# A change to a kernel

A Trainium2 kernel in raw Bass. Each change is traced through the code before it is run; then its result is given, and at the end why.

## The inputs

From the reference program:

~~~python
kernel_name = 'mk_adj_resnorm_d4_adj_r2_aa1e63'
~~~

The reference program's inputs, by name, type and shape:

~~~text
x: float32 [2048, 256]
adj: float32 [2048, 2048]
L0_gnn_W: float32 [8, 256, 32]
L0_gnn_b: float32 [8, 32]
L1_gnn_W: float32 [256, 1024]
L1_gnn_a: float32 [4, 512, 1]
L2_gnn_W1: float32 [512, 256]
L2_gnn_b1: float32 [256]
L2_gnn_W2: float32 [512, 256]
L2_gnn_b2: float32 [256]
L3_gnn_W: float32 [256, 256]
~~~

## The kernel

This version passes the check below. Parts that the changes do not touch are left out, as marked.

~~~python
import math
from contextlib import ExitStack
import concourse.bass as bass
from concourse import mybir
def graph_stack(nc, x_in, xt_in, adj_in, w0_in, b0_in, w1_in, a_in, w2a_in, b1_in, w2b_in, b2_in, w3_in, out):
    F32, F16, BF16 = mybir.dt.float32, mybir.dt.float16, mybir.dt.bfloat16
    ALU, ACT, AX = mybir.AluOpType, mybir.ActivationFunctionType, mybir.AxisListType
    P = 128
    N, D = x_in.shape
    T = N // P
    H, A2 = a_in.shape[0], a_in.shape[1]
    K2 = D // P
    R = 4
    CH = 2 * R * P
    BANKS = CH // P
    SLOTS = 4
    GROUPS = (N // CH) * H
    STEPS = GROUPS * T
    PW = D + 2
    WS = 64.0
    LCAP = 6 * math.log(2.0)
    SLOPE = 0.01
    EPS = 1e-5
    AHEAD = 3
    WARM = 28
    FRONT = 192
    POOL_LOWS = 6
    NL = 16
    LW = N // (NL // 2)
    JH = T // 2
    FIRST_LOADS = (0, 2, 1, 3)
    ctx = ExitStack()
    with ctx:
        def sb(name, shape, dt):
            return ctx.enter_context(nc.sbuf_tensor(name, shape, dt))
        def sem(name):
            return ctx.enter_context(nc.semaphore(name))
        adj = sb("adj", [P, T, N], BF16)
        x = sb("x", [P, T, D], F32)
        arena = sb("arena", [P, 2 * T * H * PW // 2], F32)
        w0 = sb("w0", [P, 2, K2, D], F16)
# ... lines 42 to 83 left out
        ps = ctx.enter_context(nc.psum_tensor("ps", [P, 8, 512], F32))
        s_dram = nc.dram_tensor("s_scratch", [H, N], F32, kind="Internal").ap()
        def part(base, words, dt, text, **kw):
            v = base[:, words[0]:words[1]]
            if dt is not F32:
                v = v.bitcast(dt)
            return v.rearrange(text, **kw) if text else v
        LOW = D + 8
        PSET = T * (LOW + D) // 2
# ... lines 93 to 95 left out
        STAGES = 4
        SW = JH * LW
# ... lines 98 to 103 left out
        VW = T * H * PW // 2
        val = [part(arena, (s * VW, (s + 1) * VW), F16, "p (t h f) -> p t h f", t=T, h=H) for s in range(2)]
        a_flat = ring_a[:, :, :].rearrange("p a c -> p (a c)")
        xs = part(a_flat, (0, R * D), F16, "p (s q f) -> p s q f", s=R, q=2)
        w0f = part(a_flat, (R * D, R * D + K2 * D), F32, "p (k f) -> p k f", k=K2)
        w3f = part(a_flat, (R * D + K2 * D, R * D + 2 * K2 * D), F32, "p (k f) -> p k f", k=K2)
        r_flat = rho[:, :, :].rearrange("p a c -> p (a c)")
        w2af = part(r_flat, (0, 4 * D), F32, "p (s k f) -> p k s f", s=2, k=K2)
        w2bf = part(r_flat, (4 * D, 8 * D), F32, "p (s k f) -> p k s f", s=2, k=K2)
        SROWS = H * T
        srow = r_flat[0:SROWS, 0:P]
        prod = part(a_flat, (2 * CH, 2 * CH + H * D), F32, "p (h f) -> p h f", h=H)
        xg = part(y[:, :, :].rearrange("p a f -> p (a f)"), (0, BANKS * D), F16, "p (s q f) -> p s q f", s=BANKS, q=2)
        sd_bank = ps[:, 7, 0:2 * H * T].rearrange("p (t c) -> p t c", t=T)
        xt = ring_hl[:, :, :, :].rearrange("p a b c -> p (a b c)").rearrange("p (t c) -> p t c", t=T)
        ld_x = [sem(f"ld_x{i}") for i in range(R)]
        ld_xt = [sem(f"ld_xt{i}") for i in range(R + 1)]
        ld_adj = [sem(f"ld_adj{i}") for i in range(STAGES)]
        ld_w0, ld_w3, ld_w1, ld_w2a, ld_w2b, ld_a, ld_b, ld_b12 = (sem(n) for n in (
            "ld_w0", "ld_w3", "ld_w1", "ld_w2a", "ld_w2b", "ld_a", "ld_b", "ld_b12"))
        s_cast, s_cast_act = sem("s_cast"), sem("s_cast_act")
        s_id0, s_id, s_one, s_nh = sem("s_id0"), sem("s_id"), sem("s_one"), sem("s_nh")
        s_wh, s_wl = sem("s_wh"), sem("s_wl")
        s_prod, s_wa, s_wah, s_was = sem("s_prod"), sem("s_wa"), sem("s_wah"), sem("s_was")
        s_xb = sem("s_xb")
        s_hi, s_lo = sem("s_hi"), sem("s_lo")
        s_warm = sem("s_warm")
        s_tc = [sem(f"s_tc{i}") for i in range(2)]
        s_accp, s_sump, s_vp = sem("s_accp"), sem("s_sump"), sem("s_vp")
        s_w, s_ph, s_c = sem("s_w"), sem("s_ph"), sem("s_c")
        s_acc, s_sum = sem("s_acc"), sem("s_sum")
        s_deg, s_degp, s_dis, s_disw = sem("s_deg"), sem("s_degp"), sem("s_dis"), sem("s_disw")
        s_u, s_v, s_h = sem("s_u"), sem("s_v"), sem("s_h")
        s_stat, s_aggr, s_ve, s_rstd, s_norm = (sem(n) for n in ("s_stat", "s_aggr", "s_ve", "s_rstd", "s_norm"))
        s_dmx, s_dmb, s_bias, s_shift, s_gam, s_ones = (sem(n) for n in (
# ... lines 139 to 149 left out
        s_out = sem("s_out")
        def tiles(eng, lo, hi, body):
            t = lo
            while t % R and t < hi:
                body(t, t % R)
                t += 1
            if hi - t > R:
                with eng.Fori(t // R, hi // R) as r:
                    for u in range(R):
                        body(r * R + u, u)
            else:
                for u in range(t, hi):
                    body(u, u % R)
        def groups(eng, body, after):
            body(0, 0, 0)
            with eng.Fori(0, H - 1) as c:
                body(c * 2 + 1, c, 1)
                body(c * 2 + 2, c + 1, 0)
            body(GROUPS - 1, H - 1, 1)
            after(GROUPS - 1)
        CHUNKS = [(0, 1), (1, 2)] + [(t, t + 2) for t in range(2, T, 2)]
        def xt_loaded(t):
            return ld_xt[t // R + 1 if t else 0], 16
        def cast_done(n):
            if n < STAGES:
                return s_cast, FIRST_LOADS.index(n) + 1
            return s_cast_act, n + 1 - STAGES
        def cast_of(n):
            src = stage[:, n % STAGES, :].rearrange("p (j w) -> p j w", j=JH)
            return adj[:, (n % 2) * JH:(n % 2 + 1) * JH, (n // 2) * LW:(n // 2 + 1) * LW], src
        PLACES = {3: {5: [0], 6: [1, 2], 7: [3, 4], 8: [5, 6], **{t: [t - 2] for t in range(9, T)}},
                  4: {6: [0], 7: [1], 8: [2, 3], 9: [4], 10: [5], 11: [6, 7], 12: [8], 13: [9], 14: [10, 11], 15: [12]}}
        TAKES = {3: {5: [0], 6: [1, 2], 7: [3, 4], 8: [5, 6], **{t: [t - 2] for t in range(9, T)}},
                 4: {4: [0], 5: [1], 6: [2, 3], 7: [4], 9: [5], 10: [6, 7], 11: [8], 12: [9], 14: [10, 11], 15: [12]}}
        LEFT = {3: T - 2, 4: T - 3}
        TURN_OVER = T - 1
        def turned(k, t):
            return s_tc[t % 2], 16 * ((k - 1) * T // 2 + t // 2 + 1)
        def prep_bank(k, u):
            return ps[:, 4 + u, :]
        at = bass.ds
        block = ctx.enter_context(nc.Block())
        @block.sync
        def _(sp):
# ... lines 194 to 197 left out
                sp.dma_start(xts[:, first:(r + 1) * R, :], xt_in[:, first:(r + 1) * R, :]).then_inc(ld_xt[r + 1], 16)
            adj_n = adj_in.rearrange("c h p w -> (c h) p w")
            def load_adj(n):
                if n >= STAGES:
                    sp.wait_ge(*cast_done(n - STAGES))
                sp.dma_start(stage[:, n % STAGES, :], adj_n[n]).then_inc(ld_adj[n % STAGES], 16)
            for n in FIRST_LOADS:
                load_adj(n)
            sp.dma_start(bias0, b0_in.rearrange("(a n) -> a n", a=1).partition_broadcast(P)).then_inc(ld_b, 16)
            for r in range(R):
                sp.dma_start(x[:, r * R:(r + 1) * R, :], xr[:, r * R:(r + 1) * R, :]).then_inc(ld_x[r], 16)
            for n in range(STAGES, 2 * STAGES + 2):
                load_adj(n)
            sp.wait_ge(s_lo, T)
            sp.dma_start(w1f, w1_in.rearrange("(k p) (h f) -> p k h f", p=P, h=H)).then_inc(ld_w1, 16)
            sp.dma_start(abc.rearrange("p h s f -> p (h s f)"),
                         a_in.rearrange("h f a -> a (h f)").partition_broadcast(P)).then_inc(ld_a, 16)
            for n in range(2 * STAGES + 2, NL - 2):
                load_adj(n)
            sp.dma_start(part(r_flat, (0, 4 * D), F32, "p (c f) -> p c f", c=4),
                         w2a_in.rearrange("(c p) f -> p c f", p=P)).then_inc(ld_w2a, 16)
            sp.dma_start(part(r_flat, (4 * D, 8 * D), F32, "p (c f) -> p c f", c=4),
                         w2b_in.rearrange("(c p) f -> p c f", p=P)).then_inc(ld_w2b, 16)
            sp.dma_start(w3f, w3_in.rearrange("(k p) f -> p k f", p=P)).then_inc(ld_w3, 16)
            for n in range(NL - 2, NL):
                load_adj(n)
            for t in range(T):
                if t >= 2:
                    sp.wait_ge(*turned(1, t - 2))
                sp.wait_ge(s_lo, T + t + 1)
                sp.dma_start_transpose(xt[:, t, :].rearrange("p (c i) -> p c i", c=2 * K2),
                                       xg[:, t % BANKS, :, :].rearrange("p q f -> p (q f)")).then_inc(s_tc[t % 2], 16)
            sp.wait_ge(s_cap, 1)
            sp.dma_start(s_dram.rearrange("h (t p) -> (h t) p", p=P), srow).then_inc(s_srow, 16)
            sp.wait_ge(s_srow, 16)
            def load_rho(h, q):
                sp.dma_start(rho[:, q, :], s_dram[at(h, 1), q * CH:(q + 1) * CH].partition_broadcast(P))\
                  .then_inc(ld_rho[q], 16)
# ... lines 236 to 241 left out
            for k in (2, 3, 4):
                if k > 2:
                    sp.wait_ge(s_w, k * T)
                for t in range(T):
                    if t >= 2:
                        sp.wait_ge(*turned(k, t - 2))
                    if k == 2 and t % R == 0:
                        if t // R < SLOTS - 1:
                            sp.wait_ge(s_mm, (GROUPS - 1) * (T - 1) + T - SLOTS + t // R + 1)
                        else:
                            sp.wait_ge(s_z, GROUPS * BANKS)
                    sp.wait_ge(s_lo, k * T + t + 1)
                    sp.dma_start_transpose(xt[:, t, :].rearrange("p (c i) -> p c i", c=2 * K2),
                                           xs[:, t % R, :, :].rearrange("p q f -> p (q f)")).then_inc(s_tc[t % 2], 16)
            def store(t, u):
                sp.wait_ge(s_norm, t + (3 * T + 1))
                sp.dma_start(out.rearrange("(t p) d -> t p d", p=P)[at(t, 1)].rearrange("a p d -> p (a d)"),
                             x[:, at(t, 1), :].rearrange("p a d -> p (a d)")).then_inc(s_out, 16)
            tiles(sp, 0, T, store)
            sp.wait_ge(s_out, 16 * T)
        LAST_BANKS = [*range(R, BANKS), *range(R)]
        prep_w = {0: w0, 2: w2a, 3: w2b, 4: w3}
        def tile_of(buf, t):
            return buf[:, at(t, 1), :].rearrange("p a f -> p (a f)")
        @block.scalar
        def _(act):
            act.dma_start(w0f, w0_in.rearrange("(k p) h e -> p k (h e)", p=P)).then_inc(ld_w0, 16)
            def w0_hi():
                act.wait_ge(ld_w0, 16)
                nc.scalar.activation(w0[:, 0, :, :], w0f, ACT.Copy, scale=WS).then_inc(s_wh, 1)
            def split_hi(k, t, u, src, ready):
                ready(act)
                if k == 2 and t >= R:
                    act.wait_ge(*turned(2, t - R))
                nc.scalar.activation(xs[:, u, 0, :], tile_of(src, t), ACT.Copy).then_inc(s_hi, 1)
            def take_p(k, t, u):
                act.wait_ge(s_w, t + (k * T + 1))
                b = prep_bank(k, u)
                dst = pset[k % 2][:, at(t, 1), 0:D].rearrange("p a f -> p (a f)")
                src = b[:, D:2 * D] if k in (2, 3) else b[:, 0:D]
                if k == 4:
                    nc.scalar.activation(tile_of(own, t), src, ACT.Copy, scale=dis2w[:, at(t, 1)])
                nc.scalar.activation(dst, src, ACT.Copy, scale=disw[:, at(t, 1)] if k == 4 else 1 / WS)\
                  .then_inc(s_ph, 1)
            def joint(k, src, ready):
                for t in range(AHEAD, T + AHEAD + 1):
                    if t < T:
                        split_hi(k, t, t % R, src, lambda e: ready(e, t))
                    if t - AHEAD > 0:
                        take_p(k, t - AHEAD - 1, (t - AHEAD - 1) % R)
            def w1_hi(kk):
                act.wait_ge(ld_w1, 16)
                ins = nc.scalar.activation(w1[:, 0, kk, :], w1ff[:, kk, :], ACT.Copy, scale=WS)
                if kk == K2 - 1:
                    ins.then_inc(s_wh, 1)
            def turned_hi(lo, hi):
                act.wait_ge(*xt_loaded(lo))
                nc.scalar.activation(xt[:, lo:hi, 0:D], xts[:, lo:hi, :], ACT.Copy).then_inc(s_hi, hi - lo)
            turned_hi(*CHUNKS[0])
            w0_hi()
            turned_hi(*CHUNKS[1])
            turned_hi(*CHUNKS[2])
            taken = 0
            for n in range(3, len(CHUNKS)):
                turned_hi(*CHUNKS[n])
                while taken < 2 * n - 4:
                    take_p(0, taken, taken % R)
                    taken += 1
            for t in range(taken, T):
                take_p(0, t, t % R)
            for n, bi in enumerate((b1_in, b2_in)):
                act.dma_start(b12[:, n, :], bi.rearrange("(a n) -> a n", a=1).partition_broadcast(P)).then_inc(ld_b12, 16)
            def cast_n(n):
                act.wait_ge(ld_adj[n % STAGES], (n // STAGES + 1) * 16)
                nc.scalar.activation(*cast_of(n), ACT.Copy).then_inc(s_cast_act, 1)
            def w2_hi():
                for buf, src, s in ((w2a, w2af, ld_w2a), (w2b, w2bf, ld_w2b)):
                    act.wait_ge(s, 16)
                    nc.scalar.activation(buf[:, 0, :, :].rearrange("p k (s f) -> p k s f", s=2), src, ACT.Copy,
                                         scale=WS).then_inc(s_wh, 1)
            def w3_hi():
                act.wait_ge(ld_w3, 16)
                nc.scalar.activation(w3[:, 0, :, :], w3f, ACT.Copy, scale=WS).then_inc(s_wh, 1)
            def was_hi():
                act.wait_ge(s_wa, 4 * K2)
                nc.scalar.activation(was[:, 0], wa[:, :, :, :], ACT.Copy, scale=WS).then_inc(s_wah, 1)
            def gat_hi(t):
                act.wait_ge(s_norm, t + 1)
                if t >= BANKS:
                    act.wait_ge(*turned(1, t - BANKS))
                nc.scalar.activation(xg[:, t % BANKS, 0, :], x[:, t, :], ACT.Copy).then_inc(s_hi, 1)
            for n in range(STAGES, 2 * STAGES + 2):
                cast_n(n)
            CAST = cast_n
            behind = {0: [(w1_hi, 0), (w1_hi, 1)], 1: [(CAST, 10)], 2: [(CAST, 11)], 3: [(CAST, 12)], 4: [(CAST, 13)],
                      5: [(w2_hi,)], 6: [(CAST, 14)], 7: [(CAST, 15)], 8: [(w3_hi,)], 13: [(was_hi,)]}
            for t in range(T):
                gat_hi(t)
                for step, *n in behind.get(t, []):
                    step(*n)
            def rho_exp(h, q):
                act.wait_ge(ld_rho[q], (h + 1) * 16)
                nc.scalar.activation(rho[:, q, :], rho[:, q, :], ACT.Exp, scale=-(1 - SLOPE),
                                     bias=capv[:, :]).then_inc(s_rx, 1)
            def value_hi(t, u):
                for half in range(2):
                    act.wait_ge(s_ht, t * 2 + (half + 1))
                    nc.scalar.activation(
                        val[0][:, at(t, 1), 2 * half:2 * half + 2, 0:D].rearrange("p a h f -> p (a h) f"),
                        ps[:, 2 * u + half, :].rearrange("p (h f) -> p h f", h=2), ACT.Copy, scale=1 / WS)\
                      .then_inc(s_yh, 1)
            for t in range(R - 1):
                value_hi(t, t)
            act.wait_ge(s_turn, 1)
            act.wait_ge(s_wl, 4)
            nc.scalar.activation(srow, ps[0:SROWS, 7, 0:P], ACT.Copy).then_inc(s_sr, 1)
            tiles(act, R - 1, T - 2 * R, value_hi)
            act.wait_ge(s_wl, 5)
            act.wait_ge(s_bias, 2)
            for h in range(H):
# ... lines 362 to 364 left out
            def exp_adj(p, h, q, jt):
                if not (isinstance(p, int) and p == 0 and jt < SLOTS):
                    act.wait_ge(s_al, p * T + (jt + 1 - SLOTS))
                act.wait_ge(s_shift, H)
                nc.scalar.activation(ring_a[:, jt % SLOTS, :], adj[:, jt, q * CH:(q + 1) * CH], ACT.Exp,
                                     bias=shift[:, at(h, 1), jt]).then_inc(s_e, 1)
            def att_hi(p, jt):
                act.wait_ge(s_a, p * T + (jt + 1))
                if jt > 3:
                    act.wait_ge(s_mm, p * (T - 1) + (jt - 3))
                elif isinstance(p, int) and p == 0:
                    act.wait_ge(s_ht, 2 * R * (jt + 1))
                elif jt == 3:
                    act.wait_ge(s_z, p * BANKS)
                else:
                    act.wait_ge(s_mm, p * (T - 1) + (jt - 2))
                nc.scalar.activation(ring_hl[:, jt % SLOTS, 0], ring_a[:, jt % SLOTS], ACT.Copy).then_inc(s_ah, 1)
            ahead = {T - 8: [(exp_adj, (0, 0, 0, 0)), (exp_adj, (0, 0, 0, 1))], T - 6: [(att_hi, (0, 0))],
                     T - 5: [(exp_adj, (0, 0, 0, 2))], T - 4: [(att_hi, (0, 1))], T - 3: [(exp_adj, (0, 0, 0, 3))],
# ... lines 384 to 388 left out
            def scale_attention(p):
                for b in range(BANKS):
                    act.wait_ge(s_rd, p * BANKS + (b + 1))
                    nc.scalar.activation(y[:, b, :], ps[:, b, 0:D], ACT.Copy, scale=rden[:, b:b + 1]).then_inc(s_ev, 1)
            def group(p, h, q):
                first = isinstance(p, int) and p == 0
                for jt in range(T):
# ... lines 396 to 406 left out
                    if jt == 8 and not (isinstance(p, int) and p == GROUPS - 1):
                        rho_exp(h + q, 1 - q)
                    if jt == T - 1 and isinstance(p, int) and p == GROUPS - 1:
                        act.wait_ge(s_al, STEPS - SLOTS + 1)
                        for t in range(AHEAD):
                            split_hi(2, t, t, x, lambda e: e.wait_ge(s_norm, t + (T + 1)))
            groups(act, group, lambda p: att_hi(p, T - 1))
            joint(2, x, lambda e, t: e.wait_ge(s_norm, t + (T + 1)))
            for k in (3, 4):
                tiles(act, 0, T, lambda t, u: take_p(k, t, u))
        @block.tensor
        def _(pe):
            TERMS = [(0, 0), (0, 1), (1, 0)]
            def project(k, t, u):
                if k == 0 and isinstance(t, int) and t == 0:
                    pe.wait_ge(s_wl, 1)
                if k > 0:
                    pe.wait_ge(*turned(k, t))
                else:
                    pe.wait_ge(s_lo, t + 1)
                if k == 2 and t < R:
                    pe.wait_ge(s_ev, BANKS * (GROUPS - 1) + 1 + t)
                elif k > 1 or (k == 0 and t >= R):
                    pe.wait_ge(s_c, t + (k * T + 1 - R))
                xtt = tile_of(xt, t)
                bank = prep_bank(k, u)
                def xpart(a, kk):
                    return xtt[:, (a * K2 + kk) * P:(a * K2 + kk + 1) * P]
                steps = [(a, b, kk) for kk in range(K2) for a, b in TERMS]
                if k == 1:
                    for n, (a, b, kk) in enumerate(steps):
                        ins = nc.tensor.matmul(sd_bank[:, t, :], xpart(a, kk),
                                               was[:, b, kk, :, :].rearrange("p s h -> p (s h)"),
                                               start=(n == 0), stop=(n == len(steps) - 1))
                    ins.then_inc(s_w, 1)
                    return
                w = prep_w[k]
                width = w.shape[3]
                for n, (a, b, kk) in enumerate(steps):
                    ins = nc.tensor.matmul(bank[:, 0:width], xpart(a, kk), w[:, b, kk, :],
                                           start=(n == 0), stop=(n == len(steps) - 1))
                ins.then_inc(s_w, 1)
            def agg_step(a, k, it, bank, j, done):
                width = D + 1 if a == 0 else D
                pp = pset[k % 2]
                lhs = adj[:, j, at(it * P, P)]
                nc.tensor.matmul(ps[:, bank, 0:width], lhs, pp[:, j, 0:width], start=(j == 0), stop=False)
                ins = nc.tensor.matmul(ps[:, bank, 0:D], lhs, pp[:, j, LOW:LOW + D], start=False, stop=(j == T - 1))
                if done:
                    ins.then_inc(s_acc, 1)
            def group0(a, k, js):
                if 0 in js and len(js) > 1:
                    order = [(j, it) for it in range(R) for j in js]
                else:
                    order = [(j, it) for j in js for it in range(R)]
                for n, (j, it) in enumerate(order):
                    if n < len(js) or it == 0:
                        pe.wait_ge(s_c, k * T + j + 1)
                    if j == 0 and a > 0:
                        pe.wait_ge(s_sum, (a - 1) * T + T - R + it + 1)
                    agg_step(a, k, it, it, j, j == T - 1)
            def joint(k, a, due, ready=lambda j: None):
                j = 0
                for t in range(T):
                    project(k, t, t % R)
                    while j < due(t):
                        ready(j)
                        group0(a, k, [j])
                        j += 1
                while j < T:
                    ready(j)
                    group0(a, k, [j])
                    j += 1
            def last_tile():
                pe.wait_ge(s_sum, 4 * T - R)
                for b, lo, hi, done in ((R - 1, 0, FRONT, s_accp), (R, FRONT, D, s_acc)):
                    for j in range(T):
                        lhs = adj[:, j, (T - 1) * P:T * P]
                        for half, first in ((0, j == 0), (1, False)):
                            ins = nc.tensor.matmul(ps[:, b, lo:hi], lhs,
                                                   pset[0][:, j, LOW * half + lo:LOW * half + hi],
                                                   start=first, stop=(half == 1 and j == T - 1))
                    ins.then_inc(done, 1)
            def rest(a, knext, ready):
                k = (0, 2, 3, 4)[a]
                def one(t, u):
                    pe.wait_ge(s_sum, t + (a * T - R + 1))
                    for j in range(T):
                        if j % JH == 0:
                            ready(t, u, j // JH)
                        for n in PLACES[knext].get(t, []) if knext in PLACES and j == T - 2 else []:
                            project(knext, n, n % R)
                        agg_step(a, k, t, u, j, j == T - 1)
                one(R, 0)
                if knext in PLACES:
                    for t in range(R + 1, T):
                        one(t, t % R)
                else:
                    tiles(pe, R + 1, T if a < 3 else T - R, one)
                if a == 3:
                    for t in range(T - R, T - 1):
                        one(t, t % R)
                    last_tile()
            def tail(k, a):
                group0(a, k, range(0, 5))
                for n, t in enumerate(range(LEFT[k], T)):
                    project(k, t, t % R)
                    group0(a, k, range(5 + 4 * n, 9 + 4 * n if t < T - 1 else T))
            pe.wait_ge(s_warm, 1)
            for _ in range(WARM):
                nc.tensor.matmul(ps[:, 0, 0:P], warm, warm, start=True, stop=True)
            def columns_cast(j):
                if j == 0:
                    pe.wait_ge(s_one, 1)
                if j % JH == 0:
                    pe.wait_ge(*cast_done(STAGES // 2 + j // JH))
            joint(0, 0, lambda t: max(2 * (t + 3 - T), 0), columns_cast)
            def cast_ready(t, u, half):
                pe.wait_ge(s_cast_act, t + (half + 1 - u % 2 - STAGES))
            rest(0, None, cast_ready)
            def values_half(t, u, half):
                xtt = tile_of(xt, t)
                if not (isinstance(t, int) and t < R):
                    pe.wait_ge(s_yl, t * 2 + (half + 1 - 2 * R))
                steps = [(a, b, kk) for kk in range(K2) for a, b in TERMS]
                for n, (a, b, kk) in enumerate(steps):
                    ins = nc.tensor.matmul(ps[:, 2 * u + half, :], xtt[:, (a * K2 + kk) * P:(a * K2 + kk + 1) * P],
                                           w1[:, b, kk, half * 512:(half + 1) * 512],
                                           start=(n == 0), stop=(n == len(steps) - 1))
                ins.then_inc(s_ht, 1)
            def values(t, u):
                for half in range(2):
                    values_half(t, u, half)
            pe.wait_ge(s_wl, 2)
            pe.wait_ge(s_was, 1)
            shares = [range(0, 3), range(3, 6), range(6, 9), range(9, 11), range(11, 13), range(13, 15)]
# ... lines 543 to 585 left out
            group(GROUPS - 1, H - 1, 1)
            pe.wait_ge(s_wl, 5)
            def attention_read(j):
                if j == 0:
                    pe.wait_ge(s_ev, BANKS * GROUPS)
# ... lines 591 to 597 left out
        def _(dve):
            def cast_n(n):
                dve.wait_ge(ld_adj[n % STAGES], (n // STAGES + 1) * 16)
                nc.vector.tensor_copy(*cast_of(n)).then_inc(s_cast, 1)
            def split_lo(k, t, u, src):
                dve.wait_ge(s_hi, t + (k * T + 1))
                nc.vector.tensor_sub(xs[:, u, 1, :], tile_of(src, t), xs[:, u, 0, :]).then_inc(s_lo, 1)
            def take(k, t, u):
                b = prep_bank(k, u)
                dve.wait_ge(s_ph, t + ((k - (k > 1)) * T + 1))
                hi = pset[k % 2][:, at(t, 1), 0:D].rearrange("p a f -> p (a f)")
                lo = pset[k % 2][:, at(t, 1), LOW:LOW + D].rearrange("p a f -> p (a f)")
                ot = tile_of(own, t)
                if k in (2, 3):
                    nc.vector.scalar_tensor_tensor(ot, b[:, 0:D], 1 / WS, b12[:, k - 2, :],
                                                   op0=ALU.mult, op1=ALU.add)
                src = b[:, D:2 * D] if k in (2, 3) else b[:, 0:D]
                nc.vector.scalar_tensor_tensor(lo, src, disw[:, at(t, 1)] if k == 4 else 1 / WS, hi,
                                               op0=ALU.mult, op1=ALU.subtract).then_inc(s_c, 1)
            def hold(s, value):
                dve.wait_ge(s, value)
                nc.vector.memset(held[:, :], 0.0)
            def statistics(l, slot):
                nc.vector.bn_stats(stat[:, slot, :], x[:, l - T, :]).then_inc(s_stat, 1)
                hold(s_stat, l + 1)
                nc.vector.bn_aggr(mv[:, slot, :], stat[:, slot, :]).then_inc(s_aggr, 1)
            def normalise(l, slot, xt_, src):
                dve.wait_ge(s_rstd, l + 1)
                nc.vector.tensor_scalar(xt_, src, mv[:, slot, 0:1], rstd[:, slot:slot + 1],
                                        ALU.subtract, ALU.mult).then_inc(s_norm, 1)
            def stages(a, k, t, u):
                q, l = t + a * T, t + (a - 2) * T
                acc, xt_, ot, ht_, tot = ps[:, u, 0:D], tile_of(x, t), tile_of(own, t), tile_of(hid, t), total[:, u, :]
                def first():
                    if a == 0:
                        dve.wait_ge(s_xb, t + 1)
                    dve.wait_ge(s_acc, q + 1)
                    if a == 0:
                        nc.vector.tensor_copy(deg[:, at(t, 1)], ps[:, u, D:D + 1]).then_inc(s_deg, 1)
                        nc.vector.tensor_tensor(tot, acc, xt_, ALU.add).then_inc(s_sum, 1)
                    elif a == 3:
                        nc.vector.scalar_tensor_tensor(ot, acc, dis[:, at(t, 1)], ot, op0=ALU.mult, op1=ALU.add)\
                          .then_inc(s_sum, 1)
                    else:
                        nc.vector.tensor_tensor(ht_ if a == 1 else ot, acc, ot, ALU.add).then_inc(s_sum, 1)
                def relu():
                    dve.wait_ge(s_sum, q + 1)
                    if a == 1:
                        nc.vector.tensor_scalar(ht_, ht_, 0.0, None, ALU.max).then_inc(s_h, 1)
                    elif a == 2:
                        nc.vector.scalar_tensor_tensor(ot, ot, 0.0, ht_, op0=ALU.max, op1=ALU.add).then_inc(s_u, 1)
                def residual():
                    if a == 2:
                        dve.wait_ge(s_u, t + 1)
                    else:
                        dve.wait_ge(s_sum, q + 1)
                    nc.vector.scalar_tensor_tensor(tot, ot, 0.0, xt_, op0=ALU.max, op1=ALU.add).then_inc(s_v, 1)
                def stats():
                    if a == 0:
                        dve.wait_ge(s_sum, q + 1)
                    else:
                        dve.wait_ge(s_v, l + 1)
                    nc.vector.bn_stats(stat[:, u, :], tot).then_inc(s_stat, 1)
                def aggregate_stats():
                    hold(s_stat, q + 1)
                    nc.vector.bn_aggr(mv[:, u, :], stat[:, u, :]).then_inc(s_aggr, 1)
                out_ = [first]
                if a in (1, 2):
                    out_.append(relu)
                if a > 1:
                    out_.append(residual)
                if a != 1:
                    out_ += [stats, aggregate_stats]
                late_ = [lambda: normalise(q, u, xt_, tot)] if a != 1 else []
                def split():
                    if t < R:
                        dve.wait_ge(*turned(k - 1, t + T - R))
                    else:
                        dve.wait_ge(*turned(k, t - R))
                    if a == 1:
                        dve.wait_ge(s_h, t + 1)
                        nc.vector.tensor_scalar(xs[:, u, 0, :], ht_, 0.0, None, ALU.max).then_inc(s_hi, 1)
                    else:
                        nc.vector.tensor_scalar(xs[:, u, 0, :], tot, mv[:, u, 0:1], rstd[:, u:u + 1],
                                                ALU.subtract, ALU.mult).then_inc(s_hi, 1)
                if k in (3, 4):
                    late_.append(split)
                return out_, late_
# ... lines 686 to 700 left out
            def last_sums():
# ... lines 702 to 704 left out
                for n, (lo, hi) in enumerate(((0, FRONT), (FRONT, D))):
# ... lines 706 to 708 left out
                    nc.vector.scalar_tensor_tensor(ot, ps[:, u + n, lo:hi], dis[:, t:t + 1], ot,
                                                   op0=ALU.mult, op1=ALU.add).then_inc(s_s, 1)
                    dve.wait_ge(s_s, (1, 4 * T)[n])
                    nc.vector.scalar_tensor_tensor(tot, ot, 0.0, x[:, t, lo:hi], op0=ALU.max, op1=ALU.add)\
# ... lines 713 to 717 left out
                nc.vector.bn_aggr(mv[:, u, :], stat_end[:, :, :]).then_inc(s_aggr, 1)
            def other_sums(a, k, fill={}):
                def one(t, u):
                    early, late_ = stages(a, k, t, u)[0], stages(a, k, t - 1, (u - 1) % R)[1]
                    if isinstance(t, int) and t == R:
                        late_ = []
                    if isinstance(t, int) and t in fill:
                        late_ += fill[t]
                    for n in range(max(len(early), len(late_))):
                        for st in early[n:n + 1] + late_[n:n + 1]:
                            st()
# ... lines 729 to 754 left out
                for t in range(LEFT[k], T) if k in TAKES else []:
                    take(k, t, t % R)
            def sum_products(n):
                dve.wait_ge(s_prod, n + 1)
                heads = slice(2 * (n % 2), 2 * (n % 2) + 2)
                nc.vector.reduce_sum(wa[:, n // 4, n // 2 % 2, heads], prod[:, heads], axis=AX.X).then_inc(s_wa, 1)
            def turned_lo(lo, hi):
                dve.wait_ge(s_hi, hi)
                nc.vector.tensor_sub(xt[:, lo:hi, D:2 * D], xts[:, lo:hi, :], xt[:, lo:hi, 0:D]).then_inc(s_lo, hi - lo)
            turned_lo(*CHUNKS[0])
            dve.wait_ge(s_wh, 1)
            nc.vector.scalar_tensor_tensor(w0[:, 1, :, :], w0f, WS, w0[:, 0, :, :],
                                           op0=ALU.mult, op1=ALU.subtract).then_inc(s_wl, 1)
            turned_lo(*CHUNKS[1])
            casts_after = {6: 0, 9: 2, 12: 1, 15: 3}
            for t in range(T):
                take(0, t, t % R)
                if t in casts_after:
                    cast_n(casts_after[t])
            def weight_lo(n, buf, src, halves=range(K2)):
                dve.wait_ge(s_wh, n + 1)
                for kk in halves:
                    hi, lo = buf[:, 0, kk, :], buf[:, 1, kk, :]
                    if n in (2, 3):
                        hi, lo = (v.rearrange("p (s f) -> p s f", s=2) for v in (hi, lo))
                    ins = nc.vector.scalar_tensor_tensor(lo, src[:, kk], WS, hi, op0=ALU.mult, op1=ALU.subtract)
                if kk == K2 - 1:
                    ins.then_inc(s_wl, 1)
            def was_lo():
                dve.wait_ge(s_wah, 1)
                nc.vector.scalar_tensor_tensor(was[:, 1], wa[:, :, :, :], WS, was[:, 0],
                                               op0=ALU.mult, op1=ALU.subtract).then_inc(s_was, 1)
            fill = {t: [lambda t=t: sum_products(t - R - 1)] for t in range(R + 1, R + 1 + 4 * K2)}
            fill[8].append(lambda: weight_lo(1, w1, w1ff, [0]))
            fill[9].append(lambda: weight_lo(1, w1, w1ff, [1]))
            fill[15] = [was_lo]
            lines = [stages(0, 1, t, t) for t in range(R)]
            for line in lines:
                line[0][0]()
            for early, late_ in lines:
                for st in early[1:] + late_:
                    st()
            other_sums(0, 1, fill)
            weight_lo(2, w2a, w2af)
            weight_lo(3, w2b, w2bf)
            weight_lo(4, w3, w3f)
            def value_lo(t, u):
                for half in range(2):
                    dve.wait_ge(s_yh, t * 2 + (half + 1))
                    hi, lo = (val[s][:, at(t, 1), 2 * half:2 * half + 2, 0:D].rearrange("p a h f -> p (a h) f")
                              for s in range(2))
                    nc.vector.scalar_tensor_tensor(lo, ps[:, 2 * u + half, :].rearrange("p (h f) -> p h f", h=2),
                                                   1 / WS, hi, op0=ALU.mult, op1=ALU.subtract).then_inc(s_yl, 1)
            value_lo(0, 0)
            nc.vector.memset(val[0][:, :, :, D], float(H)).then_inc(s_ones, 1)
            value_lo(1, 1)
            dve.wait_ge(s_w, 2 * T)
            nc.vector.tensor_scalar(sd[:, :, :, :].rearrange("p s h t -> p t (s h)"), sd_bank, 1 / WS, None,
                                    ALU.mult).then_inc(s_c, T)
            dve.wait_ge(s_c, 2 * T)
            nc.vector.reduce_max(dmx[:, :], dall[:, :, :].rearrange("p t h -> p h t"), axis=AX.X).then_inc(s_dmx, 1)
            value_lo(2, 2)
            dve.wait_ge(s_dmb, 1)
            nc.vector.tensor_scalar(bias_b[:, :], dmb[:, :], -SLOPE, None, ALU.mult).then_inc(s_bias, 1)
            nc.vector.tensor_scalar(bias_g[:, :], dmb[:, :], -(1 - SLOPE), LCAP, ALU.mult, ALU.add).then_inc(s_bias, 1)
            dve.wait_ge(s_bias, 2)
            for h in range(H):
# ... lines 822 to 834 left out
            def weights(p, h, q, jt):
                if jt == 0:
                    dve.wait_ge(s_rx, p + 1)
                dve.wait_ge(s_e, p * T + (jt + 1))
                a = ring_a[:, jt % SLOTS, :]
                nc.vector.scalar_tensor_tensor(a, rho[:, q, :], gam[:, at(h, 1), jt], a, op0=ALU.max, op1=ALU.mult)\
                  .then_inc(s_a, 1)
            def att_lo(p, jt):
                dve.wait_ge(s_ah, p * T + (jt + 1))
                nc.vector.tensor_sub(ring_hl[:, jt % SLOTS, 1], ring_a[:, jt % SLOTS], ring_hl[:, jt % SLOTS, 0])\
                  .then_inc(s_al, 1)
# ... lines 846 to 852 left out
            def invert_sums(p, banks):
                for b in banks:
                    dve.wait_ge(s_z, p * BANKS + (b + 1))
                    nc.vector.reciprocal(rden[:, b:b + 1], ps[:, b, D:D + 1]).then_inc(s_rd, 1)
            def take_attention(p, q, banks=range(BANKS)):
                for n in range(BANKS + 1):
# ... lines 859 to 867 left out
                    nc.vector.scalar_tensor_tensor(xt_, ps[:, b, 0:D], rden[:, b:b + 1], xt_,
                                                   op0=ALU.mult, op1=ALU.add).then_inc(s_ev, 1)
            def chunk_statistics(q, it):
                if it == 0:
                    dve.wait_ge(s_add, 32 * (GROUPS - 1))
                if it == BANKS:
                    dve.wait_ge(s_ev, BANKS * GROUPS)
                statistics(T + it, it % R)
            def chunk_normalise(it):
                normalise(T + it, it % R, x[:, it, :], x[:, it, :])
# ... lines 878 to 894 left out
            def end(p):
                att_lo(p, T - 1)
                chunk_normalise(BANKS - 2)
                chunk_statistics(0, BANKS - 1)
                take_attention(p, 1, LAST_BANKS)
            groups(dve, group, end)
            dve.wait_ge(ld_b12, 32)
            for t in range(T):
                take(2, t, t % R)
# ... lines 904 to 907 left out
                if t == 0:
                    dve.wait_ge(s_lo, 2 * T + POOL_LOWS)
                if t + POOL_LOWS < T:
                    split_lo(2, t + POOL_LOWS, (t + POOL_LOWS) % R, x)
# ... lines 912 to 918 left out
        def _(pool):
            nc.gpsimd.memset(warm, 0.0).then_inc(s_warm, 1)
            nc.gpsimd.memset(ident[:, :], 0.0).then_inc(s_id0, 1)
            nc.gpsimd.memset(pset[0][:, :, D:D + 1], 1.0).then_inc(s_one, 1)
            pool.wait_ge(s_id0, 1)
            nc.gpsimd.affine_select(out=ident[:, :], in_=ident[:, :], compare_op=ALU.not_equal, fill=1.0, base=0,
                                    pattern=[[-1, P]], channel_multiplier=1).then_inc(s_id, 1)
            nc.gpsimd.memset(neghalf[:, :], -0.5).then_inc(s_nh, 1)
            nc.gpsimd.memset(epsv[:, :], EPS).then_inc(s_nh, 1)
            nc.gpsimd.memset(capv[:, :], LCAP).then_inc(s_nh, 1)
            pool.wait_ge(s_id, 1)
            nc.gpsimd.tensor_copy(ident_f[:, :], ident[:, :]).then_inc(s_idf, 1)
            nc.gpsimd.memset(head_of[:, :], 1.0).then_inc(s_hs, 1)
            pool.wait_ge(s_hs, 1)
            nc.gpsimd.affine_select(out=head_of[:, :], in_=head_of[:, :], compare_op=ALU.is_ge, fill=0.0, base=0,
                                    pattern=[[-T, H]], channel_multiplier=1).then_inc(s_hs, 1)
            pool.wait_ge(s_hs, 2)
            nc.gpsimd.affine_select(out=head_of[:, :], in_=head_of[:, :], compare_op=ALU.is_ge, fill=0.0, base=T - 1,
                                    pattern=[[T, H]], channel_multiplier=-1).then_inc(s_hs, 1)
            pool.wait_ge(s_nh, 3)
            pool.wait_ge(s_lo, CHUNKS[2][0])
            for lo, hi in CHUNKS[2:]:
                pool.wait_ge(s_hi, hi)
                nc.gpsimd.tensor_sub(xt[:, lo:hi, D:2 * D], xts[:, lo:hi, :], xt[:, lo:hi, 0:D]).then_inc(s_lo, hi - lo)
            pool.wait_ge(ld_b, 16)
            for t in range(T):
                pool.wait_ge(ld_x[t // R], 16)
                nc.gpsimd.tensor_tensor(x[:, t, :], x[:, t, :], bias0, ALU.add).then_inc(s_xb, 1)
            def product(n):
                if n == 0:
                    pool.wait_ge(ld_w1, 16)
                    pool.wait_ge(ld_a, 16)
                heads = slice(2 * (n % 2), 2 * (n % 2) + 2)
                if n >= 2:
                    pool.wait_ge(s_wa, n - 1)
                nc.gpsimd.tensor_tensor(prod[:, heads], w1f[:, n // 4, heads], abc[:, heads, n // 2 % 2, :], ALU.mult)\
                  .then_inc(s_prod, 1)
            def inv_std(l, slot):
                pool.wait_ge(s_aggr, l + 1)
                nc.gpsimd.tensor_tensor(veps[:, slot:slot + 1], mv[:, slot, 1:2], epsv[:, :], ALU.add).then_inc(s_ve, 1)
                pool.wait_ge(s_ve, l + 1)
                nc.gpsimd.tensor_tensor(rstd[:, slot:slot + 1], veps[:, slot:slot + 1], neghalf[:, 0:1], ALU.pow)\
                  .then_inc(s_rstd, 1)
            def prep_lo(k, t, u, src):
                pool.wait_ge(s_hi, t + (k * T + 1))
                to = xg[:, t % BANKS] if k == 1 else xs[:, u]
                nc.gpsimd.tensor_sub(to[:, 1, :], tile_of(src, t), to[:, 0, :]).then_inc(s_lo, 1)
            for t in range(T + 2):
                if t < T:
                    inv_std(t, t % R)
                if t >= 2:
                    prep_lo(1, t - 2, (t - 2) % R, x)
                if 0 <= t - R < 4 * K2:
                    product(t - R)
            pool.wait_ge(s_dmx, 1)
            nc.gpsimd.partition_all_reduce(dmb[:, :], dmx[:, :], P, bass.bass_isa.ReduceOp.max).then_inc(s_dmb, 1)
            pool.wait_ge(s_deg, T)
            nc.gpsimd.tensor_scalar(degp[:, :], deg[:, :], 1.0, None, ALU.add).then_inc(s_degp, 1)
            pool.wait_ge(s_degp, 1)
            nc.gpsimd.tensor_tensor(dis[:, :], degp[:, :], neghalf[:, :], ALU.pow).then_inc(s_dis, 1)
            pool.wait_ge(s_dis, 1)
            nc.gpsimd.tensor_scalar(disw[:, :], dis[:, :], 1 / WS, None, ALU.mult).then_inc(s_disw, 1)
            pool.wait_ge(s_disw, 1)
            nc.gpsimd.tensor_tensor(dis2w[:, :], disw[:, :], dis[:, :], ALU.mult).then_inc(s_disw, 1)
            for p in range(GROUPS - 1):
                for half in range(2):
                    pool.wait_ge(s_ev, p * BANKS + (half + 1) * R)
                    first = (p % 2) * BANKS + half * R
                    nc.gpsimd.dma_start(x[:, first:first + R, :], y[:, half * R:(half + 1) * R, :], accum_op=ALU.add)\
                      .then_inc(s_add, 16)
# ... lines 989 to 996 left out
            def norm_and_last_lo(t, u):
                inv_std(t + 2 * T, u)
                prep_lo(4, t, u, x)
            tiles(pool, 0, T, norm_and_last_lo)
            tiles(pool, 3 * T, 4 * T, inv_std)
_ORDER = ["x", "adj", "L0_gnn_W", "L0_gnn_b", "L1_gnn_W", "L1_gnn_a", "L2_gnn_W1", "L2_gnn_b1", "L2_gnn_W2",
          "L2_gnn_b2", "L3_gnn_W"]
def kernel(**inputs):
# ... lines 1005 to 1019 left out
    for k in (_ORDER[0], "x_turned", *_ORDER[1:]):
        a = np.ascontiguousarray(host[k])
        arrays[f"in_{k}"] = a
        args.append(nc.dram_tensor(f"in_{k}", a.shape, _mybir.dt.from_np(a.dtype), kind="ExternalInput").ap())
    args.append(nc.dram_tensor("out_x", host["x"].shape, _mybir.dt.float32, kind="ExternalOutput").ap())
# ... lines 1025 to 1028 left out
~~~

## The check

Each version is built for the chip and then run in the instruction-level simulator with its race detector on. The run must end, and the outputs must be finite and agree with the reference within bounds. A version can fail by a data race, a semaphore race, a deadlock, NaN or inf, wrong values, a read of memory that it has not written, or a refusal by the build. The simulator fills memory that was never written with NaN and refuses most reads of bytes that still belong to an earlier tile.

## Change 1, to the kernel above

~~~diff
--- before.py
+++ after.py
@@ -119,11 +119,13 @@
         ld_x = [sem(f"ld_x{i}") for i in range(R)]
         ld_xt = [sem(f"ld_xt{i}") for i in range(R + 1)]
         ld_adj = [sem(f"ld_adj{i}") for i in range(STAGES)]
-        ld_w0, ld_w3, ld_w1, ld_w2a, ld_w2b, ld_a, ld_b, ld_b12 = (sem(n) for n in (
-            "ld_w0", "ld_w3", "ld_w1", "ld_w2a", "ld_w2b", "ld_a", "ld_b", "ld_b12"))
+        ld_w0 = [sem(f"ld_w0{i}") for i in range(K2)]
+        ld_w3, ld_w1, ld_w2a, ld_w2b, ld_a, ld_b, ld_b12 = (sem(n) for n in (
+            "ld_w3", "ld_w1", "ld_w2a", "ld_w2b", "ld_a", "ld_b", "ld_b12"))
         s_cast, s_cast_act = sem("s_cast"), sem("s_cast_act")
         s_id0, s_id, s_one, s_nh = sem("s_id0"), sem("s_id"), sem("s_one"), sem("s_nh")
         s_wh, s_wl = sem("s_wh"), sem("s_wl")
+        s_w0h, s_w0l = sem("s_w0h"), sem("s_w0l")
         s_prod, s_wa, s_wah, s_was = sem("s_prod"), sem("s_wa"), sem("s_wah"), sem("s_was")
         s_xb = sem("s_xb")
         s_hi, s_lo = sem("s_hi"), sem("s_lo")
@@ -172,8 +174,8 @@
             return ld_xt[t // R + 1 if t else 0], 16
         def cast_done(n):
             if n < STAGES:
-                return s_cast, FIRST_LOADS.index(n) + 1
-            return s_cast_act, n + 1 - STAGES
+                return (s_cast_act if n % 2 else s_cast), n // 2 + 1
+            return s_cast_act, n + 1 - STAGES // 2
         def cast_of(n):
             src = stage[:, n % STAGES, :].rearrange("p (j w) -> p j w", j=JH)
             return adj[:, (n % 2) * JH:(n % 2 + 1) * JH, (n // 2) * LW:(n // 2 + 1) * LW], src
@@ -204,15 +206,22 @@
             for n in FIRST_LOADS:
                 load_adj(n)
             sp.dma_start(bias0, b0_in.rearrange("(a n) -> a n", a=1).partition_broadcast(P)).then_inc(ld_b, 16)
-            for r in range(R):
+            def load_x(r):
                 sp.dma_start(x[:, r * R:(r + 1) * R, :], xr[:, r * R:(r + 1) * R, :]).then_inc(ld_x[r], 16)
-            for n in range(STAGES, 2 * STAGES + 2):
-                load_adj(n)
+            load_x(0)
+            load_adj(4)
+            load_x(1)
+            load_adj(5)
             sp.wait_ge(s_lo, T)
             sp.dma_start(w1f, w1_in.rearrange("(k p) (h f) -> p k h f", p=P, h=H)).then_inc(ld_w1, 16)
             sp.dma_start(abc.rearrange("p h s f -> p (h s f)"),
                          a_in.rearrange("h f a -> a (h f)").partition_broadcast(P)).then_inc(ld_a, 16)
-            for n in range(2 * STAGES + 2, NL - 2):
+            load_adj(6)
+            load_adj(7)
+            load_x(2)
+            load_adj(8)
+            load_x(3)
+            for n in range(9, NL - 2):
                 load_adj(n)
             sp.dma_start(part(r_flat, (0, 4 * D), F32, "p (c f) -> p c f", c=4),
                          w2a_in.rearrange("(c p) f -> p c f", p=P)).then_inc(ld_w2a, 16)
@@ -265,10 +274,13 @@
             return buf[:, at(t, 1), :].rearrange("p a f -> p (a f)")
         @block.scalar
         def _(act):
-            act.dma_start(w0f, w0_in.rearrange("(k p) h e -> p k (h e)", p=P)).then_inc(ld_w0, 16)
-            def w0_hi():
-                act.wait_ge(ld_w0, 16)
-                nc.scalar.activation(w0[:, 0, :, :], w0f, ACT.Copy, scale=WS).then_inc(s_wh, 1)
+            w0r = w0_in.rearrange("(k p) h e -> p k (h e)", p=P)
+            for kk in range(K2):
+                act.dma_start(w0f[:, kk, :], w0r[:, kk, :]).then_inc(ld_w0[kk], 16)
+            def w0_hi(kk):
+                act.wait_ge(ld_w0[kk], 16)
+                nc.scalar.activation(w0[:, 0, kk, :], w0f[:, kk, :], ACT.Copy, scale=WS)\
+                  .then_inc(s_wh if kk == K2 - 1 else s_w0h, 1)
             def split_hi(k, t, u, src, ready):
                 ready(act)
                 if k == 2 and t >= R:
@@ -298,17 +310,15 @@
                 act.wait_ge(*xt_loaded(lo))
                 nc.scalar.activation(xt[:, lo:hi, 0:D], xts[:, lo:hi, :], ACT.Copy).then_inc(s_hi, hi - lo)
             turned_hi(*CHUNKS[0])
-            w0_hi()
-            turned_hi(*CHUNKS[1])
-            turned_hi(*CHUNKS[2])
-            taken = 0
-            for n in range(3, len(CHUNKS)):
-                turned_hi(*CHUNKS[n])
-                while taken < 2 * n - 4:
-                    take_p(0, taken, taken % R)
-                    taken += 1
-            for t in range(taken, T):
+            w0_hi(0)
+            w0_hi(1)
+            for chunk in CHUNKS[1:5]:
+                turned_hi(*chunk)
+            turned_after = {0: 5, 1: 6, 3: 7, 5: 8}
+            for t in range(T):
                 take_p(0, t, t % R)
+                if t in turned_after:
+                    turned_hi(*CHUNKS[turned_after[t]])
             for n, bi in enumerate((b1_in, b2_in)):
                 act.dma_start(b12[:, n, :], bi.rearrange("(a n) -> a n", a=1).partition_broadcast(P)).then_inc(ld_b12, 16)
             def cast_n(n):
@@ -330,11 +340,14 @@
                 if t >= BANKS:
                     act.wait_ge(*turned(1, t - BANKS))
                 nc.scalar.activation(xg[:, t % BANKS, 0, :], x[:, t, :], ACT.Copy).then_inc(s_hi, 1)
-            for n in range(STAGES, 2 * STAGES + 2):
+            for n in (1, 3, 4, 5):
                 cast_n(n)
+            w1_hi(0)
+            w1_hi(1)
+            cast_n(6)
             CAST = cast_n
-            behind = {0: [(w1_hi, 0), (w1_hi, 1)], 1: [(CAST, 10)], 2: [(CAST, 11)], 3: [(CAST, 12)], 4: [(CAST, 13)],
-                      5: [(w2_hi,)], 6: [(CAST, 14)], 7: [(CAST, 15)], 8: [(w3_hi,)], 13: [(was_hi,)]}
+            behind = {0: [(CAST, 7)], 3: [(CAST, 8)], 4: [(CAST, 9)], 5: [(CAST, 10)], 6: [(CAST, 11)], 7: [(CAST, 12)],
+                      8: [(CAST, 13)], 9: [(CAST, 14)], 10: [(w2_hi,)], 11: [(CAST, 15)], 12: [(was_hi,)], 13: [(w3_hi,)]}
             for t in range(T):
                 gat_hi(t)
                 for step, *n in behind.get(t, []):
@@ -419,7 +432,7 @@
             TERMS = [(0, 0), (0, 1), (1, 0)]
             def project(k, t, u):
                 if k == 0 and isinstance(t, int) and t == 0:
-                    pe.wait_ge(s_wl, 1)
+                    pe.wait_ge(s_w0l, 1)
                 if k > 0:
                     pe.wait_ge(*turned(k, t))
                 else:
@@ -443,6 +456,8 @@
                 w = prep_w[k]
                 width = w.shape[3]
                 for n, (a, b, kk) in enumerate(steps):
+                    if k == 0 and isinstance(t, int) and t == 0 and n == len(TERMS):
+                        pe.wait_ge(s_wl, 1)
                     ins = nc.tensor.matmul(bank[:, 0:width], xpart(a, kk), w[:, b, kk, :],
                                            start=(n == 0), stop=(n == len(steps) - 1))
                 ins.then_inc(s_w, 1)
@@ -522,7 +537,7 @@
                     pe.wait_ge(*cast_done(STAGES // 2 + j // JH))
             joint(0, 0, lambda t: max(2 * (t + 3 - T), 0), columns_cast)
             def cast_ready(t, u, half):
-                pe.wait_ge(s_cast_act, t + (half + 1 - u % 2 - STAGES))
+                pe.wait_ge(s_cast_act, t + (half + 1 - u % 2 - STAGES // 2))
             rest(0, None, cast_ready)
             def values_half(t, u, half):
                 xtt = tile_of(xt, t)
@@ -762,11 +777,13 @@
                 dve.wait_ge(s_hi, hi)
                 nc.vector.tensor_sub(xt[:, lo:hi, D:2 * D], xts[:, lo:hi, :], xt[:, lo:hi, 0:D]).then_inc(s_lo, hi - lo)
             turned_lo(*CHUNKS[0])
-            dve.wait_ge(s_wh, 1)
-            nc.vector.scalar_tensor_tensor(w0[:, 1, :, :], w0f, WS, w0[:, 0, :, :],
-                                           op0=ALU.mult, op1=ALU.subtract).then_inc(s_wl, 1)
-            turned_lo(*CHUNKS[1])
-            casts_after = {6: 0, 9: 2, 12: 1, 15: 3}
+            for kk, hi_made, lo_made in ((0, s_w0h, s_w0l), (1, s_wh, s_wl)):
+                dve.wait_ge(hi_made, 1)
+                nc.vector.scalar_tensor_tensor(w0[:, 1, kk, :], w0f[:, kk, :], WS, w0[:, 0, kk, :],
+                                               op0=ALU.mult, op1=ALU.subtract).then_inc(lo_made, 1)
+            for chunk in CHUNKS[1:4]:
+                turned_lo(*chunk)
+            casts_after = {9: 0, 12: 2}
             for t in range(T):
                 take(0, t, t % R)
                 if t in casts_after:
@@ -784,10 +801,10 @@
                 dve.wait_ge(s_wah, 1)
                 nc.vector.scalar_tensor_tensor(was[:, 1], wa[:, :, :, :], WS, was[:, 0],
                                                op0=ALU.mult, op1=ALU.subtract).then_inc(s_was, 1)
-            fill = {t: [lambda t=t: sum_products(t - R - 1)] for t in range(R + 1, R + 1 + 4 * K2)}
+            fill = {t: [lambda t=t: sum_products(t - R)] for t in range(R, R + 4 * K2)}
             fill[8].append(lambda: weight_lo(1, w1, w1ff, [0]))
             fill[9].append(lambda: weight_lo(1, w1, w1ff, [1]))
-            fill[15] = [was_lo]
+            fill[13] = [was_lo]
             lines = [stages(0, 1, t, t) for t in range(R)]
             for line in lines:
                 line[0][0]()
@@ -936,8 +953,8 @@
             nc.gpsimd.affine_select(out=head_of[:, :], in_=head_of[:, :], compare_op=ALU.is_ge, fill=0.0, base=T - 1,
                                     pattern=[[T, H]], channel_multiplier=-1).then_inc(s_hs, 1)
             pool.wait_ge(s_nh, 3)
-            pool.wait_ge(s_lo, CHUNKS[2][0])
-            for lo, hi in CHUNKS[2:]:
+            pool.wait_ge(s_lo, CHUNKS[4][0])
+            for lo, hi in CHUNKS[4:]:
                 pool.wait_ge(s_hi, hi)
                 nc.gpsimd.tensor_sub(xt[:, lo:hi, D:2 * D], xts[:, lo:hi, :], xt[:, lo:hi, 0:D]).then_inc(s_lo, hi - lo)
             pool.wait_ge(ld_b, 16)
@@ -968,8 +985,8 @@
                     inv_std(t, t % R)
                 if t >= 2:
                     prep_lo(1, t - 2, (t - 2) % R, x)
-                if 0 <= t - R < 4 * K2:
-                    product(t - R)
+                if 0 <= t - 2 < 4 * K2:
+                    product(t - 2)
             pool.wait_ge(s_dmx, 1)
             nc.gpsimd.partition_all_reduce(dmb[:, :], dmx[:, :], P, bass.bass_isa.ReduceOp.max).then_inc(s_dmb, 1)
             pool.wait_ge(s_deg, T)
~~~

### Trace

1. Hunks in order.
 - Semaphores: `ld_w0` becomes a list of K2; `s_w0h`, `s_w0l` are new.
 - `cast_done`: adj pieces 0 and 2 count on `s_cast`, 1 and 3 on `s_cast_act`; later ones shift by 2.
 - SP: the order of `load_x`, `load_adj`, w1 and a.
 - ACT: w0 loaded and cast per kk; `turned_hi` order; casts 1, 3, 4, 5, then `w1_hi`, then cast 6; a new `behind` table.
 - PE: `project(0, 0)` waits `s_w0l` and later `s_wl`; `cast_ready` shifts by STAGES // 2.
 - DVE: w0 low halves per kk; chunks 1 to 3; casts 0 and 2 only; `fill` one trip earlier; `was_lo` at 13.
 - Pool: chunks from 4; `product` two trips earlier.

2. Sizes. `groups` covers 2H groups, so N/CH = 2, N = 2048, T = 16, JH = 8, LW = 256. H = 4 and D = 256, K2 = 2. CHUNKS are (0,1), (1,2), (2,4), (4,6), (6,8), (8,10), (10,12), (12,14), (14,16). Lines 42-83, 93-95 and 98-103 are left out, and with them the places of `xts`, `w1f`, `abc` and `stage`; their aliasing is judged only by the printed waits.

3. Cast counts. ACT runs casts 1, 3, 4, 5, 6, then 7 to 15: 14 increments. `n + 1 - STAGES // 2` gives 3 for n = 4, 8 for n = 9 and 14 for n = 15; `n // 2 + 1` gives 1 and 2 for n = 1 and 3. DVE gives `s_cast` 1 and 2 for n = 0 and 2. PE's `columns_cast` waits n = 2 at j = 0 (`s_cast` 2, which covers piece 0) and n = 3 at j = 8 (`s_cast_act` 2, which covers piece 1). These are the columns of tiles 0 to 3. In `cast_ready`, t = 4 asks 3 then 4 (pieces 4, 5); t = 5 the same; t = 15 asks 13 then 14 (pieces 14, 15). All match.

4. Stage slots. `load_adj(4)` waits `s_cast` 1, load 5 `s_cast_act` 1, load 6 `s_cast` 2, load 7 `s_cast_act` 2, load 8 `s_cast_act` 3. Each names the last reader of its slot. Each slot's next load follows the cast that waited the previous 16, so two DMAs never share one `ld_adj` slot in flight. This closes.

5. w0 halves. DMA kk raises `ld_w0[kk]` by 16. ACT's kk = 0 raises `s_w0h`, kk = 1 raises `s_wh` to 1. DVE waits each and raises `s_w0l`, then `s_wl` to 1. In `steps` kk is outermost, with three terms each, so n = 3 is the first use of kk = 1, and there `pe.wait_ge(s_wl, 1)` stands. Both hi and lo of each half are therefore complete. The later numbering of `s_wh` (w1 2, w2 3 and 4, w3 5) and of `s_wl` is unchanged, because `w2_hi` at 10 still precedes `w3_hi` at 13. Slices `w0[:, 0, kk, :]` and `w0f[:, kk, :]` are both [128, 256].

6. Layer 0 halves of x. DVE makes chunks 0 to 3, raising `s_lo` to 6; Pool waits `CHUNKS[4][0]` = 6, then makes chunks 4 to 8, to 16. Could counts from two engines mix? The wait for 6 puts all DVE increments first. ACT makes chunks 0 to 4 before any `take_p`, so tiles 0 to 7 can be projected. Chunk 5 follows `take_p(0)`, 6 follows 1, 7 follows 3, 8 follows 5. Tile 8 needs chunk 5, already issued by then. No cycle.

7. Can PE stall between takes and casts? `due(14)` = 2, so j = 0 is tried after project 14 and waits for cast 2, which DVE runs after `take(0, 12)`. That take needs only project 12. j = 8 comes after project 15, and ACT's casts 1 and 3 need only `take_p(15)`. Closed.

8. SP order. Load 5 waits ACT's cast 1, then `s_lo` 16, then w1 and a are issued. `xts` is last read by the subtractions that raise `s_lo`, so 16 still covers its readers. ACT's casts 4 and 5 need loads 4 and 5, already issued; `w1_hi` needs `ld_w1`; cast 6 needs load 6, which waits `s_cast` 2. Pool needs all `ld_x` before its first `inv_std`. `load_x(3)` follows load 8, which waits ACT's third cast (4), and nothing there depends on a norm. No cycle.

9. The `behind` table as a chain. DVE's norm(t) runs in `one(t + 1)` after acc(t + 1).
 - acc(6) needs casts 6 (before gat_hi 0) and 7 (behind gat_hi 0). acc(8) needs 8 and 9 (behind 3, 4); gat_hi(4) needs norm(4), hence acc(5).
 - acc(10) needs cast 11, behind gat_hi(6), whose norm needs acc(7).
 - acc(12) needs cast 13, behind 8, whose norm needs acc(9).
 - acc(14) needs cast 15, behind 11, whose norm needs acc(12).
 Each link points backwards.

10. `gat_hi(8)` also waits `turned(1, 0)`, so SP must leave its adj loads. Load 15 waits `cast_done(11)` = 10; the tenth ACT cast is 11, behind gat_hi(6). Load 14 wants 9, cast 10, behind gat_hi(5). Both precede gat_hi(8), so the transposes are reached. This is the tightest place, and it closes.

11. Products. Pool's product(n) is at trip n + 2, after inv_std(n + 2) and `prep_lo(1, n)`. DVE's sum(n) is in one(n + 4).
 - product(0) follows inv_std(2) and gat_hi(0), both served while DVE runs its first four lines; inv_std(3) comes one Pool trip later, so norm(3) is not blocked.
 - product(2) at trip 4 waits `s_wa` 1, and one(4) runs sum(0).
 - For t = R, `late_ = []` is set before `late_ += fill[t]`, so sum(0) is kept. The driver of `one` is left out, but the existing R test already takes t as an int.
 - product(7) at trip 9 waits `s_wa` 6, sum(5) in one(9). The n % 2 buffer is protected by `s_wa, n - 1`.
 `fill[8]` and `fill[9]` exist in range(4, 12).

12. was. `was_hi` behind 12 waits `s_wa` 8, given in one(11). `was_lo` is the second late item of one(13), after `normalise(12)`, so gat_hi(12) can proceed. ACT's earlier items (cast 15, `w2_hi`) need only loads already issued before the transposes. Pool's inv_std(12) follows prep_lo(1, 9), which needs gat_hi(9) and norm(9) from one(10). Closes.

13. Remaining memory. `w3f` (words 1536-2048), `w0f` (1024-1536) and `prod` (2048-3072) are disjoint in `ring_a`; ACT still waits `s_wl` 4 and 5 afterwards. `w1` is written before gat_hi(0) now; its placement is left out, and its read data is held by `ld_w1`. Three semaphores are added net, which is small.

14. Weighing. No fault was met. The riskiest points are the delayed cast chain before `gat_hi(8)`, closed by cast 11 standing behind gat_hi(6), and kk = 1 of w0, closed by the wait at `n == len(TERMS)`. What remains is unseen aliasing around the earlier w1 load and cast. The forecast is a pass.

Verdict before the run: it passes the check (chance of passing: 88 in 100).

### Result

The version passed the check. It also gave the right result on a Trainium2 chip.

## Why change 1 passed

A near version failed with a data race:

~~~text
RaceCondition: Single-core race (core 0)
READ(arena) without proper synchronization with prior op WRITE(arena) which is DVE instruction #617, but this READ is only synchronized with DVE instructions through #616.
Prior Instruction I-7765 : DVE TensorScalarPtr wait:S[s_sum]>=17 out=[dt.float32@arena_set+12416:[[16512, 128], [1, 256]]] in=[dt.float32@arena_set+12416:[[16512, 128], [1, 256]], 0] op0=AluOpType.max reverse0=False op1=AluOpType.bypass reverse1=False apply_transpose=False is_tensor_scalar_addr=False is_scalar_tensor_tensor=False is_tensor_tensor_scan=False negate_second_output=False  update:S[s_wh]++1
[cut]
~~~

From that version to this one:

~~~diff
--- before.py
+++ after.py
@@ -778,8 +778,8 @@
                 nc.vector.tensor_sub(xt[:, lo:hi, D:2 * D], xts[:, lo:hi, :], xt[:, lo:hi, 0:D]).then_inc(s_lo, hi - lo)
             turned_lo(*CHUNKS[0])
-            for kk, s_h, s_l in ((0, s_w0h, s_w0l), (1, s_wh, s_wl)):
-                dve.wait_ge(s_h, 1)
+            for kk, hi_made, lo_made in ((0, s_w0h, s_w0l), (1, s_wh, s_wl)):
+                dve.wait_ge(hi_made, 1)
                 nc.vector.scalar_tensor_tensor(w0[:, 1, kk, :], w0f[:, kk, :], WS, w0[:, 0, kk, :],
-                                               op0=ALU.mult, op1=ALU.subtract).then_inc(s_l, 1)
+                                               op0=ALU.mult, op1=ALU.subtract).then_inc(lo_made, 1)
             for chunk in CHUNKS[1:4]:
                 turned_lo(*chunk)
~~~

The easiest place to break is the new loop over the w0 halves, through its loop names. `_(dve)` is one Python function. `stages`, defined above the loop, holds closures over `s_h`: `relu` does `.then_inc(s_h, 1)` for a == 1 and `split` does `dve.wait_ge(s_h, t + 1)`.

The near version wrote `for kk, s_h, s_l in (...)`. That makes `s_h` a local of `_(dve)`, left bound to `s_wh` when the loop ends, and closures read it when called.

The message shows this: a max on `arena_set` waits `s_sum>=17` (a = 1, t = 0: 16 + 0 + 1) and carries `update:S[s_wh]++1` where the code says `s_h`. `s_wh` already holds 5 from the weight halves, so the wait for 1 in `split` passes at once. The read synchronized only through #616 is likely that `split` reading `ht_`; the message is cut before the reader.

Rule for two DVE instructions: a read after a write needs a wait or an explicit drain between them; by the Trainium skill's Vector page, the DRAIN after every DVE op does not make it safe. The rebinding itself is in the code.

Here `hi_made` and `lo_made` leave `s_h` as the outer semaphore, so `dve.wait_ge(s_h, t + 1)` orders `relu` before `split`.

The trace in hindsight. The forecast was right. Step 5 came nearest: it followed `s_w0h`, `s_w0l`, `s_wh` and `s_wl` correctly, but did not ask whether the new loop names hide a semaphore used by closures in the same function, the place where the near version broke.

Step 7 is false twice. "That take needs only project 12": `take(0, 12)` waits `s_ph` 13, raised by ACT's `take_p`. "need only `take_p(15)`": casts 1 and 3 also wait `ld_adj[1]` and `ld_adj[3]` at 16. Neither adds a cycle.

The cast, product and load chains of steps 8 to 12 are borne out by the run. The aliasing doubt in step 13 rested on left-out lines; the run met no fault there.

To carry over. When a change adds a loop inside an engine's block function, check that its loop variables do not reuse a semaphore name that closures in that function read later, since they will wait on and raise the rebound one.
